# A change to a kernel

A Trainium2 kernel in Tile. Each change is traced through the code before it is run; then its result is given, and at the end why.

## The inputs

From the reference program:

~~~python
kernel_name = 'mk_cond_resid_d1_seqx_r4_d36b50'
def setup_inputs(seed: int=0):
    np.random.seed(seed)
    _w = jnp.asarray
    def _rec_inputs():
        import jax
        import jax.numpy as jnp
        _rk = jax.random.key(seed)
        x = -0.0005207 + 1.001 * jax.random.normal(jax.random.fold_in(_rk, 1), (8, 512, 256), jnp.float32)
        _lenS = 512 - jax.random.randint(jax.random.fold_in(_rk, 7), (8,), 0, max(1, 512 // 4) + 1, jnp.int32)
        _lenS2 = 512 - jax.random.randint(jax.random.fold_in(_rk, 8), (8,), 0, max(1, 512 // 4) + 1, jnp.int32)
        fside_Bx8_0 = jax.random.uniform(jax.random.fold_in(_rk, 11), (8, 8), jnp.float32, 0.0, 0.556406)
        condB_sharedgateprob = jax.random.uniform(jax.random.fold_in(_rk, 12), (8,), jnp.float32, 0.0, 0.794948)
        return (x, fside_Bx8_0, condB_sharedgateprob)
    x, fside_Bx8_0, condB_sharedgateprob = _rec_inputs()
    def _L0_cond_setup():
        import jax, jax.numpy as jnp
        import numpy as np
        E, B, S, D, F = (8, 2, 256, 256, 1024)
        key = jax.random.key(seed)
        ks = jax.random.split(key, 9)
        sc_d = 1.0 / np.sqrt(D)
        sc_f = 1.0 / np.sqrt(F)
        hidden_states = jax.random.normal(ks[0], (B, S, D), dtype=jnp.float32)
        gating_probs = jax.nn.softmax(jax.random.normal(ks[1], (B, E), dtype=jnp.float32), axis=-1)
        shared_gate_prob = jax.nn.sigmoid(jax.random.normal(ks[2], (B, 1), dtype=jnp.float32))
        Wg = jax.random.normal(ks[3], (E, D, F), dtype=jnp.float32) * sc_d
        Wu = jax.random.normal(ks[4], (E, D, F), dtype=jnp.float32) * sc_d
        Wd = jax.random.normal(ks[5], (E, F, D), dtype=jnp.float32) * sc_f
        Sg = jax.random.normal(ks[6], (D, F), dtype=jnp.float32) * sc_d
        Su = jax.random.normal(ks[7], (D, F), dtype=jnp.float32) * sc_d
        Sd = jax.random.normal(ks[8], (F, D), dtype=jnp.float32) * sc_f
        return {'hidden_states': hidden_states, 'gating_probs': gating_probs, 'shared_gate_prob': shared_gate_prob, 'Wg': Wg, 'Wu': Wu, 'Wd': Wd, 'Sg': Sg, 'Su': Su, 'Sd': Sd}
    _L0_cond_all = _L0_cond_setup()
    _L0_cond_in = {k: v for k, v in _L0_cond_all.items() if k in ('Wg', 'Wu', 'Wd', 'Sg', 'Su', 'Sd')}
    del _L0_cond_all
    return {'x': x, 'fside_Bx8_0': fside_Bx8_0, 'condB_sharedgateprob': condB_sharedgateprob, 'L0_cond_Wg': _L0_cond_in['Wg'], 'L0_cond_Wu': _L0_cond_in['Wu'], 'L0_cond_Wd': _L0_cond_in['Wd'], 'L0_cond_Sg': _L0_cond_in['Sg'], 'L0_cond_Su': _L0_cond_in['Su'], 'L0_cond_Sd': _L0_cond_in['Sd']}
~~~

## The kernel

This version passes the check below.

~~~python
from contextlib import ExitStack
import concourse.bass as bass
import concourse.tile as tile
from concourse import mybir
from concourse.bass import ts
from concourse.masks import make_identity
from concourse._compat import with_exitstack
F32 = mybir.dt.float32
AF = mybir.ActivationFunctionType
ALU = mybir.AluOpType
PSUM = bass.MemoryType.PSUM
@with_exitstack
def kernel_body(
    ctx: ExitStack,
    tc: tile.TileContext,
    x: bass.AP,
    gates: bass.AP,
    shared_gate: bass.AP,
    Wg: bass.AP,
    Wu: bass.AP,
    Wd: bass.AP,
    Sg: bass.AP,
    Su: bass.AP,
    Sd: bass.AP,
    out: bass.AP,
):
    nc = tc.nc
    B, S, D = x.shape
    E, _, F = Wg.shape
    P = 128
    NT = S // P
    NE = E + 1
    NI = 4
    GRP = F // (NI * P)
    NH = B // NI
    CI = (0.0, 1.0, -1.0, 2.0)
    PAIRS = ((1, 0), (0, 2), (3, 0), (1, 2), (3, 1), (3, 2))
    STARRED = 3
    OWN = (0, 1, 2, 3)
    const = ctx.enter_context(tc.tile_pool(name="const", bufs=1))
    wpool = ctx.enter_context(tc.tile_pool(name="w", bufs=5))
    atpool = ctx.enter_context(tc.tile_pool(name="at", bufs=3))
    upool = ctx.enter_context(tc.tile_pool(name="u", bufs=3))
    xpool = ctx.enter_context(tc.tile_pool(name="xp", bufs=4))
    vpool = ctx.enter_context(tc.tile_pool(name="v", bufs=3))
    bpool = ctx.enter_context(tc.tile_pool(name="b", bufs=2))
    ppool = ctx.enter_context(tc.tile_pool(name="p", bufs=6))
    ddpool = ctx.enter_context(tc.tile_pool(name="dd", bufs=8))
    hpool = ctx.enter_context(tc.tile_pool(name="h", bufs=11))
    sumpool = ctx.enter_context(tc.tile_pool(name="sum", bufs=8))
    tpool = ctx.enter_context(tc.tile_pool(name="t", bufs=2))
    apool = ctx.enter_context(tc.tile_pool(name="ap", bufs=1))
    zpool = ctx.enter_context(tc.tile_pool(name="z", bufs=6))
    spool = ctx.enter_context(tc.tile_pool(name="s", bufs=4))
    dpool = ctx.enter_context(tc.tile_pool(name="d", bufs=2))
    iopool = ctx.enter_context(tc.tile_pool(name="io", bufs=2))
    dram = ctx.enter_context(
        tc.tile_pool(name="dram", bufs=1, space=bass.MemoryType.DRAM)
    )
    ps_g = ctx.enter_context(tc.tile_pool(name="ps_g", bufs=3, space=PSUM))
    ps_o = ctx.enter_context(tc.tile_pool(name="ps_o", bufs=1, space=PSUM))
    ident = const.tile([P, P], F32, name="ident")
    make_identity(nc, ident)
    gp = nc.gpsimd
    ve = nc.vector
    paced = [False]
    def transfer(to, at):
        ins = nc.sync.dma_start(to, at)
        if paced[0]:
            traced = reversed(nc.cur_bb.bb.instructions)
            product = next(i for i in traced if i.engine == mybir.EngineType.PE)
            tc.add_manual_dep(
                ins.ins, product.name,
                mybir.DependencyInfo(
                    mybir.DependencyClass.NoSync, mybir.DependencyReason.DATA
                ),
            )
    def weights(e):
        return (Wg[e], Wu[e], Wd[e]) if e < E else (Sg, Su, Sd)
    coef = const.tile([P, NE, B], F32, name="coef")
    gt = const.tile([P, B, E], F32, name="gt")
    sgt = const.tile([P, B], F32, name="sgt")
    def load_gates():
        nc.scalar.dma_start(
            gt.rearrange("p b e -> p (b e)"),
            gates.rearrange("b e -> (b e)").partition_broadcast(P),
        )
        nc.scalar.dma_start(sgt, shared_gate.partition_broadcast(P))
    def make_coef():
        rest = const.tile([P, B], F32, name="rest")
        gp.tensor_scalar(rest, sgt, -1.0, 1.0, ALU.mult, ALU.add)
        for e in range(E):
            gp.tensor_tensor(coef[:, e, :], gt[:, :, e], rest, ALU.mult)
        gp.tensor_copy(coef[:, E, :], sgt)
    scratch = {}
    back = {}
    xhub = {}
    xdram = {}
    turned = [False, False]
    po_next = [0]
    held = [False, False]
    def new_po(name, turns=False):
        k = po_next[0]
        if held[k]:
            k = 1 - k
        if not turns:
            po_next[0] = 1 - k
        return ps_o.tile([P, S], F32, tag=f"po{k}", name=name), k
    def turn(bank, blocks):
        for t, block in enumerate(blocks):
            nc.tensor.transpose(bank[:, ts(t, P)], block, ident)
    def load_rows(pool, tag, b):
        rows = []
        for c in range(2):
            if pool is not iopool:
                t = pool.tile([P, 2, D], F32, tag=tag, name=f"xin{b}_{c}")
            elif c == 0:
                both = pool.tile([P, NT, D], F32, tag=tag, name=f"xin{b}")
            if pool is iopool:
                t = both[:, 2 * c : 2 * c + 2]
            transfer(
                t, x[b].rearrange("(p t) d -> p t d", t=NT)[:, 2 * c : 2 * c + 2, :]
            )
            rows.append(t)
        return rows
    def squares(a, b, q):
        return a[b].rearrange("s (k q d) -> q s k d", k=2, d=32)[q]
    def load_turned(to, b):
        at = x[b].rearrange("(c r t) d -> r t c d", r=32, t=NT)
        for k in (1, 0):
            for q in range(4):
                transfer(
                    to[k][ts(q, 32)].rearrange("r (t c d) -> r t c d", t=NT, d=32),
                    at[:, :, :, ts(4 * k + q, 32)],
                )
    def first_products(u, rows):
        xt = xhub[0, 0] = xpool.tile([P, 2, S], F32, tag="x", name="x0_0")
        banks = []
        for k in range(2):
            pt, n = new_po(f"ptx0_0_{k}")
            turned[n] = True
            banks.append(pt)
        for m in range(2):
            u.bank[0, 0, m] = new_bank(u, m, "c00")
        def half(t, c):
            return t.rearrange("d (l t h) -> d l t h", l=4, h=32)[:, :, 2 * c : 2 * c + 2]
        def bring(c, k):
            at = banks[k].rearrange("d (l t h) -> d t h l", l=4, h=32)
            for t in range(2):
                nc.tensor.transpose(at[:, 2 * c + t], rows[c][:, t, ts(k, P)], ident)
            (nc.scalar.copy if k else ve.tensor_copy)(half(xt[:, k], c), half(banks[k], c))
        def product(c, m):
            nc.tensor.matmul(
                half(u.bank[0, 0, m], c), u.raw[0][:, m, 0], half(xt[:, 0], c),
                start=c == 0, stop=True, skip_group_check=True,
            )
        bring(0, 0)
        bring(0, 1)
        product(0, 0)
        bring(1, 0)
        product(0, 1)
        bring(1, 1)
        product(1, 0)
        product(1, 1)
    def turn_x(h, rows):
        for i in range(1, NI):
            xt = xpool.tile([P, 2, S], F32, tag="x", name=f"x{h}_{i}")
            for n_, k in enumerate((1, 0)):
                pt, n = new_po(f"ptx{h}_{i}_{k}")
                at = pt.rearrange("d (l t h) -> d t h l", l=4, h=32)
                for t in range(NT):
                    nc.tensor.transpose(at[:, t], rows[i][t // 2][:, t % 2, ts(k, P)], ident)
                turned[n] = True
                if k == 1:
                    nc.scalar.copy(xt[:, 1], pt)
                else:
                    ve.scalar_tensor_tensor(
                        xt[:, 0], xt[:, 1], -CI[i], pt, ALU.mult, ALU.add
                    )
                if n_ == 1:
                    xhub[h, i] = xt
                yield
    def prepare(h):
        def tile_of(name):
            return iopool.tile([P, 2, S], F32, tag="io", name=f"{name}{h}")
        for i in range(NI):
            to = xdram[h, i] = dram.tile([P, 2, S], F32, tag=f"xd{h}_{i}", name=f"xd{h}_{i}")
            rows = [
                zpool.tile([P, S], F32, tag="z", name=f"xin{i}_{k}_{h}") for k in range(2)
            ]
            load_turned(rows, NI * h + i)
            yield
            yield
            both = tile_of(f"xt{i}_")
            for k in (1, 0):
                ve.transpose(both[:, k], rows[k])
                if k == 0 and CI[i] != 0.0:
                    ve.scalar_tensor_tensor(
                        both[:, 0], both[:, 1], -CI[i], both[:, 0], ALU.mult, ALU.add
                    )
                yield
            yield
            for k in (1, 0):
                transfer(to[:, k], both[:, k])
            yield
        for p, (i, j) in enumerate(PAIRS):
            d = CI[i] - CI[j]
            to = dram.tile([P, 3, S], F32, tag=f"xs{h}_{p}", name=f"xs{h}_{p}")
            at = {}
            for n in (i, j):
                at[n] = tile_of(f"f{p}_{n}_")
                transfer(at[n], xdram[h, n])
            yield
            yield
            v, B_i, B_j = at[i][:, 0], at[i][:, 1], at[j][:, 1]
            gp.tensor_tensor(v, v, at[j][:, 0], ALU.subtract)
            if d != 1.0:
                gp.tensor_scalar(v, v, 1.0 / d, 0.0, ALU.mult, ALU.add)
            yield
            gp.tensor_tensor(B_j, v, B_j, ALU.add)
            yield
            gp.tensor_tensor(B_i, v, B_i, ALU.add)
            yield
            yield
            yield
            for k, made in enumerate((v, B_j, B_i)):
                transfer(to[:, k], made)
            scratch[h, p] = to
            yield
    def load_x(h, i):
        xhub[h, i] = xpool.tile([P, 2, S], F32, tag="x", name=f"x{h}_{i}")
        transfer(xhub[h, i], xdram[h, i])
    def x_difference(u, p):
        i, j = PAIRS[p]
        v = vpool.tile([P, S], F32, tag="v", name=f"v{u.name}_{p}")
        if (u.h, p) not in scratch:
            d = CI[i] - CI[j]
            ve.tensor_sub(v, xhub[u.h, i][:, 0], xhub[u.h, j][:, 0])
            if d != 1.0:
                nc.scalar.mul(v, v, 1.0 / d)
        else:
            transfer(v, scratch[u.h, p][:, 0])
        u.V[p] = v
    def x_sums(u, p):
        i, j = PAIRS[p]
        v = u.V[p]
        b = bpool.tile([P, 2, S], F32, tag="b", name=f"b{u.name}_{p}")
        if (u.h, p) not in scratch:
            ve.tensor_add(b[:, 0], v, xhub[u.h, j][:, 1])
            gp.tensor_tensor(b[:, 1], v, xhub[u.h, i][:, 1], ALU.add)
            scratch[u.h, p] = dram.tile(
                [P, 3, S], F32, tag=f"xs{u.h}_{p}", name=f"xs{u.h}_{p}"
            )
            u.store.append((scratch[u.h, p], v, b))
        else:
            transfer(b, scratch[u.h, p][:, 1:3])
        u.VB[p] = b
    def store_forms(u):
        for to, v, b in u.store:
            transfer(to[:, 0], v)
            transfer(to[:, 1:3], b)
        u.store = []
    def touch_banks():
        banks = [
            pool.tile([P, S], F32, tag=tag, name=f"touch{tag}{k}")
            for pool, tag, n in ((ps_g, "g0", 3), (ps_g, "g1", 3), (ps_o, "po0", 1), (ps_o, "po1", 1))
            for k in range(n)
        ]
        zero = zpool.tile([P, 2 * S], mybir.dt.bfloat16, tag="z", name="zero")[:, :S]
        ve.memset(zero, 0.0)
        warm = const.tile([P, 1], F32, name="warm")
        nc.scalar.activation(warm, ident[:, 0:1], AF.Silu)
        for bank in banks:
            nc.tensor.matmul(bank, zero[:, 0:P], zero, start=True, stop=True)
    class Unit:
        pass
    units = []
    for h in range(NH):
        for e in range(NE):
            for g in range(GRP):
                u = Unit()
                u.n, u.h, u.e, u.g = len(units), h, e, g
                u.opens = e == 0 and g == 0
                u.closes = e == NE - 1 and g == GRP - 1
                u.name = f"{h}_{e}_{g}"
                u.raw, u.at, u.U, u.W, u.V, u.VB = {}, {}, {}, {}, {}, {}
                u.Ps, u.Ds, u.f, u.bank, u.h_ = {}, {}, {}, {}, {}
                u.sg, u.rows, u.cols, u.X, u.store = {}, {}, {}, {}, []
                u.sums = []
                u.ad, u.Ud, u.Wd = {}, {}, {}
                units.append(u)
    def load_w(u, i, queue=transfer):
        if i not in u.raw:
            u.raw[i] = wpool.tile([P, 2, 2, P], F32, tag="w", name=f"w{u.name}_{i}")
        t = u.raw[i]
        known = (u.e, u.g, "at", i) in forms
        for m in range(2):
            block = weights(u.e)[m][:, ts(NI * u.g + i, P)]
            if known:
                queue(t[:, m, 0], block[0:P])
            else:
                queue(t[:, m], block.rearrange("(k p) f -> p k f", p=P))
        if known:
            queue(t[:, :, 1], forms[u.e, u.g, "at", i])
    forms = {}
    def keep_form(u, name, p, tile_):
        if u.h:
            return
        at = dram.tile(
            list(tile_.shape), F32, tag=f"f{name}{u.name}{p}", name=f"f{name}{u.name}_{p}"
        )
        forms[u.e, u.g, name, p] = at
        lag = 10 if name in ("ad", "Ud") else 4
        made.append((clock[0] + lag, at, tile_))
        made.sort(key=lambda m: m[0])
    made = []
    clock = [0]
    def store_made():
        clock[0] += 1
        while made and made[0][0] <= clock[0]:
            _, to, tile_ = made.pop(0)
            transfer(to, tile_)
    def known_form(u, name, p, tile_):
        if u.h == 0 or (u.e, u.g, name, p) not in forms:
            return False
        transfer(tile_, forms[u.e, u.g, name, p])
        return True
    def make_at(u, i):
        raw = u.raw[i]
        if CI[i] == 0.0 or u.h:
            u.at[i] = raw[:, :, 1]
            return
        t = atpool.tile([P, 2, P], F32, tag="at", name=f"at{u.name}_{i}")
        at_of(t, CI[i], raw[:, :, 0], raw[:, :, 1])
        u.at[i] = t
        keep_form(u, "at", i, t)
    def at_of(t, c, a, A):
        if c == -1.0:
            gp.tensor_tensor(t, A, a, ALU.subtract)
        else:
            gp.tensor_tensor(t, a, A, ALU.add)
            if c == 2.0:
                gp.tensor_tensor(t, t, a, ALU.add)
    def w_difference(u, p):
        i, j = PAIRS[p]
        U = upool.tile([P, 2, P], F32, tag="u", name=f"u{u.name}_{p}")
        u.U[p] = U
        if not known_form(u, "U", p, U):
            gp.tensor_tensor(U, u.at[i], u.at[j], ALU.subtract)
            keep_form(u, "U", p, U)
    def w_sums(u, p):
        i, j = PAIRS[p]
        d = CI[i] - CI[j]
        W = bpool.tile([P, 2, 2, P], F32, tag="wb", name=f"wb{u.name}_{p}")
        u.W[p] = W
        if known_form(u, "W", p, W):
            return
        a = [u.raw[k][:, :, 0] for k in (i, j)]
        if d != 1.0:
            for r in range(2):
                nc.scalar.mul(W[:, r], a[r], d)
                a[r] = W[:, r]
        gp.tensor_tensor(W[:, 0], u.U[p], a[0], ALU.subtract)
        gp.tensor_tensor(W[:, 1], a[1], u.U[p], ALU.subtract)
        keep_form(u, "W", p, W)
    def load_d(u):
        t = dpool.tile([P, NI, D], F32, tag="wd", name=f"wd{u.name}")
        r0 = NI * u.g * P
        transfer(
            t, weights(u.e)[2][r0 : r0 + NI * P].rearrange("(c p) d -> p c d", p=P)
        )
        u.raw_d = t
    def make_ad(u):
        a, A = u.raw_d[:, :, 0:P], u.raw_d[:, :, P : 2 * P]
        t = dpool.tile([P, NI - 1, P], F32, tag="ad", name=f"ad{u.name}")
        known = known_form(u, "ad", 0, t)
        for i in range(NI):
            u.ad[i] = A[:, i]
            if CI[i] != 0.0:
                u.ad[i] = t[:, i - 1]
                if not known:
                    at_of(u.ad[i], CI[i], a[:, i], A[:, i])
        if known:
            return
        keep_form(u, "ad", 0, t)
        u.a2 = dpool.tile([P, NI, P], F32, tag="a2", name=f"a2{u.name}", bufs=1)
        gp.tensor_scalar(u.a2, a, 2.0, 0.0, ALU.mult, ALU.add)
    def d_forms(u, p):
        i, j = PAIRS[p]
        lo, hi = min(i, j), max(i, j)
        made = upool.tile([P, 3, P], F32, tag="ud", name=f"ud{u.name}_{p}", bufs=6)
        U, W = made[:, 0], made[:, 1:3]
        u.Ud[p] = U
        u.Wd[p] = {lo: W[:, 0], hi: W[:, 1]}
        if known_form(u, "Ud", p, made):
            return
        gp.tensor_tensor(U, u.ad[i], u.ad[j], ALU.subtract)
        at, d = U.unsqueeze(1).to_broadcast([P, 2, P]), CI[i] - CI[j]
        for c, a in ((2.0, u.a2), (1.0, u.raw_d)):
            if d >= c:
                gp.tensor_tensor(W, at, a[:, lo : hi + 1 : hi - lo, 0:P], ALU.subtract)
                at, d = W, d - c
        keep_form(u, "Ud", p, made)
    def new_bank(u, m, name, spare=False):
        if spare and u.n == 0:
            turned[m] = False
            return ps_o.tile([P, S], F32, tag=f"po{m}", name=f"{name}{m}_{u.name}")
        return ps_g.tile([P, S], F32, tag=f"g{m}", name=f"{name}{m}_{u.name}")
    def finish(u, m, i, j, bank):
        if m == 0:
            s = spool.tile([P, S], F32, tag="sg", name=f"sg{i}{j}_{u.name}")
            nc.scalar.activation(s, bank, AF.Silu)
            u.sg[i, j] = s
        else:
            b = NI * u.h + j
            t = hpool.tile([P, S], F32, tag="h", name=f"h{i}{j}_{u.name}")
            ve.scalar_tensor_tensor(
                t, u.sg[i, j], coef[:, u.e, b : b + 1], bank, ALU.mult, ALU.mult
            )
            u.h_[i, j] = t
    def P_step(u, i, m):
        if (i, i, m) not in u.bank:
            bank = u.bank[i, i, m] = new_bank(u, m, f"c{i}{i}", i == 3)
            nc.tensor.matmul(
                bank, u.raw[i][:, m, 0], xhub[u.h, i][:, 0], start=True, stop=True
            )
        bank = u.bank[i, i, m]
        if i < 3:
            t = ppool.tile([P, S], F32, tag="p", name=f"P{i}{m}_{u.name}")
            nc.scalar.copy(t, bank)
            u.Ps[i, m] = t
        for p, (k, j) in enumerate(PAIRS):
            if max(k, j) == i and not plain(u, p):
                o = u.Ps[min(k, j), m]
                t = o
                if i < 3:
                    t = zpool.tile([P, S], F32, tag="z", name=f"f{k}{j}{m}_{u.name}")
                if k == i:
                    ve.tensor_sub(t, o, bank)
                else:
                    ve.tensor_sub(t, bank, o)
                u.f[p, m] = t
    def Q_step(u, i, m):
        bank = u.bank[i, i, m]
        nc.tensor.matmul(
            bank, u.at[i][:, m], xhub[u.h, i][:, 1],
            start=False, stop=True, skip_group_check=True,
        )
        t = ddpool.tile([P, S], F32, tag="dd", name=f"D{i}{m}_{u.name}")
        u.Ds[i, m] = t
        if u.n == 0 and m == 1:
            nc.scalar.copy(t, bank)
        finish(u, m, i, i, bank)
        if u.n or m == 0:
            nc.scalar.copy(t, bank)
    def seed(u, p):
        if plain(u, p):
            return
        i, j = PAIRS[p]
        for m in range(2):
            u.bank[j, i, m] = new_bank(u, m, f"c{j}{i}")
            nc.scalar.copy(u.bank[j, i, m], u.f[p, m])
    def plain(u, p):
        return u.n == 0 and p == 0
    def plain_weights(u, p):
        u.T = {}
        for i, j in (PAIRS[p], PAIRS[p][::-1]):
            a, A = u.raw[i][:, :, 0], u.raw[i][:, :, 1]
            u.T[i, j] = A
            if CI[j] != 0.0:
                u.T[i, j] = upool.tile([P, 2, P], F32, tag="u", name=f"t{u.name}_{i}{j}")
                at_of(u.T[i, j], CI[j], a, A)
    def plain_step(u, i, j, m, last):
        if (i, j, m) not in u.bank:
            u.bank[i, j, m] = new_bank(u, m, f"c{i}{j}")
        bank = u.bank[i, j, m]
        nc.tensor.matmul(
            bank,
            u.T[i, j][:, m] if last else u.raw[i][:, m, 0],
            xhub[u.h, j][:, 1 if last else 0],
            start=not last, stop=True, skip_group_check=last,
        )
        if last:
            finish(u, m, i, j, bank)
    def R1_step(u, p, m):
        i, j = PAIRS[p]
        if plain(u, p):
            plain_step(u, j, i, m, False)
            return
        bank = u.bank[j, i, m]
        nc.tensor.matmul(
            bank, u.U[p][:, m], u.V[p], start=False, stop=True, skip_group_check=True
        )
        other = new_bank(u, m, f"c{i}{j}")
        u.bank[i, j, m] = other
        ve.tensor_sub(other, u.Ds[j, m], bank)
    def R_step(u, p, m, r):
        i, j = PAIRS[p] if r == 0 else PAIRS[p][::-1]
        bank = u.bank[i, j, m]
        nc.tensor.matmul(
            bank, u.W[p][:, r, m], u.VB[p][:, r],
            start=False, stop=True, skip_group_check=True,
        )
        if r == 1:
            ve.tensor_add(bank, bank, u.Ds[j, m])
        finish(u, m, i, j, bank)
    def h_sums(u, p):
        i, j = PAIRS[p]
        if not starred(u, p):
            return
        u.X[p] = tpool.tile([P, S], F32, tag="t", name=f"X{p}_{u.name}")
        ve.tensor_sub(u.X[p], u.h_[j, i], u.h_[i, j])
        for k, l in ((i, j), (j, i)):
            for which, n in (("rows", k), ("cols", l)):
                u.sums.append((which, n, (k, l)))
    def add_sum(u):
        which, n, at = u.sums.pop(0)
        sums = getattr(u, which)
        first = n not in sums
        if first:
            sums[n] = sumpool.tile([P, S], F32, tag="sum", name=f"{which}{n}_{u.name}")
        gp.tensor_tensor(sums[n], u.h_[n, n] if first else sums[n], u.h_[at], ALU.add)
    def flush_sums(u, which, n):
        while any(w == which and k == n for w, k, _ in u.sums):
            add_sum(u)
    def starred(u, p):
        return u.n + 1 < len(units) or p < STARRED
    def closes(u, p):
        return ending(u) and starred(u, p) or u.n + 2 == len(units) and p >= STARRED
    def ending(u):
        return u.closes and u.h + 1 == NH
    kept = {}
    def keep(u, acc, *keys):
        for key in keys:
            if key in acc:
                kept[key] = dram.tile(
                    [P, S], F32, tag=f"kept{key[0]}{key[1]}", name=f"kept{key[0]}{key[1]}"
                )
                transfer(kept[key], acc[key])
    def down(u, acc):
        opened = u.closes and u.h + 1 < NH
        def tile_of(key):
            acc[key] = apool.tile(
                [P, S], F32, tag=f"acc{key[0]}{key[1]}", name=f"acc{key[0]}{key[1]}_{u.h}"
            )
            return acc[key]
        def put(key, bank, s):
            if key not in acc:
                if s == 1.0:
                    nc.scalar.copy(tile_of(key), bank)
                else:
                    nc.scalar.mul(tile_of(key), bank, s)
            elif s == 1.0:
                ve.tensor_add(acc[key], bank, acc[key])
            elif s == -1.0:
                ve.tensor_sub(acc[key], acc[key], bank)
            else:
                ve.scalar_tensor_tensor(acc[key], bank, s, acc[key], ALU.mult, ALU.add)
        def seeded(key, w, b):
            po, k = new_po(f"{key[0]}{key[1]}_{u.name}")
            full = key in acc and not turned[k]
            turned[k] = False
            if full:
                nc.scalar.copy(po, acc[key])
            nc.tensor.matmul(
                po, w, b, start=not full, stop=True, skip_group_check=full
            )
            return po, full
        def carried(key, w, b):
            po, full = seeded(key, w, b)
            if full:
                nc.scalar.copy(acc[key], po)
            else:
                put(key, po, 1.0)
            return po if full else acc[key]
        def single(key, w, b):
            po, k = new_po(f"{key[0]}{key[1]}_{u.name}")
            turned[k] = False
            nc.tensor.matmul(po, w, b, start=True, stop=True)
            return po, k
        late = []
        def close_late():
            while late:
                p, i, j, d = late.pop(0)
                V = acc["V", p]
                if d == 1.0:
                    gp.tensor_tensor(acc["b", i], acc["b", i], V, ALU.add)
                    gp.tensor_tensor(acc["b", j], acc["b", j], V, ALU.subtract)
                else:
                    put(("b", i), V, 1.0 / d)
                    put(("b", j), V, -1.0 / d)
        def pair(p):
            i, j = PAIRS[p]
            d = CI[i] - CI[j]
            A, k = single(("r", p), u.Wd[p][i], u.h_[i, j])
            put(("B", j), A, 1.0)
            held[k] = True
            close_late()
            yield
            args = u.Wd[p][j], u.h_[j, i]
            if p in OWN and not closes(u, p):
                carried(("S", p), *args)
            else:
                if p in OWN:
                    o, full = seeded(("S", p), *args)
                    if not full:
                        ve.tensor_add(o, o, acc["S", p])
                else:
                    o, _ = single(("s", p), *args)
                put(("B", i), o, -1.0)
                put(("V", p), o, -1.0)
            yield
            nc.tensor.matmul(
                A, u.Ud[p], u.X[p], start=False, stop=True, skip_group_check=True
            )
            put(("V", p), A, 1.0)
            if closes(u, p):
                late.append((p, i, j, d))
            held[k] = False
            po_next[0] = 1 - k
            if opened:
                keep(u, acc, ("V", p), ("S", p))
            yield
        if u.n + 1 < len(units):
            order = (0, 1, 2, 3, 4, "p0", "q0", 5, "q1", "p1", "q2", "p2", "q3", "p3")
        else:
            order = (0, 1, 2, "q1", "q2", "p1", "q0", "p2", "q3", "p0", "p3")
        done = {}
        for what in order:
            if isinstance(what, int):
                yield from pair(what)
                continue
            close_late()
            i = int(what[1])
            if what[0] == "p":
                flush_sums(u, "rows", i)
                done[what] = carried(("b", i), u.raw_d[:, i, 0:P], u.rows[i])
            else:
                flush_sums(u, "cols", i)
                po, _ = single(("q", i), u.ad[i], u.cols[i])
                put(("B", i), po, 1.0)
                done[what] = po
            if opened:
                keep(u, acc, ("b" if what[0] == "p" else "B", i))
            if ending(u) and f"p{i}" in done and f"q{i}" in done:
                if CI[i] != 0.0:
                    put(("B", i), done[f"p{i}"], -CI[i])
                for r in (0, 1):
                    ends[u.h, i, r] = acc["bB"[r], i]
            yield
    def load_back(h, i):
        if (h, i) not in back:
            xr = iopool.tile([P, S // 32, 2, 32], F32, tag="io", name=f"xr{h}_{i}")
            for q in range(4):
                transfer(xr[ts(q, 32)], squares(x, NI * h + i, q))
            back[h, i] = xr
        return back[h, i]
    def turn_back(h, i, r):
        b = NI * h + i
        block = ends.pop((h, i, r))
        pt, n = new_po(f"pto{b}_{r}")
        turned[n] = True
        turn(pt, [block[:, ts(t, P)] for t in range(NT)])
        pt = pt.rearrange("p (t d) -> p t d", t=NT)
        for c, xr in enumerate(last_rows[i]):
            part = xr[:, :, ts(r, P)]
            ve.tensor_add(part, pt[:, 2 * c : 2 * c + 2], part)
    def close_rows(h):
        def pair_of(name):
            return iopool.tile([P, 2, S], F32, tag="io", name=f"{name}_{h}")
        for i in range(NI):
            y = pair_of(f"y{i}")
            for r in range(2):
                transfer(y[:, r], kept["bB"[r], i])
            yield
            for p, (k, j) in enumerate(PAIRS):
                if i not in (k, j):
                    continue
                s = (1.0 if i == k else -1.0) / (CI[k] - CI[j])
                vs = pair_of(f"vs{i}_{p}")
                transfer(vs[:, 0], kept["V", p])
                if p in OWN:
                    transfer(vs[:, 1], kept["S", p])
                yield
                yield
                if p in OWN:
                    ve.tensor_sub(vs[:, 0], vs[:, 0], vs[:, 1])
                    if i == k:
                        ve.tensor_sub(y[:, 1], y[:, 1], vs[:, 1])
                    yield
                ve.scalar_tensor_tensor(y[:, 0], vs[:, 0], s, y[:, 0], ALU.mult, ALU.add)
                yield
            if CI[i] != 0.0:
                ve.scalar_tensor_tensor(
                    y[:, 1], y[:, 0], -CI[i], y[:, 1], ALU.mult, ALU.add
                )
            xr = load_back(h, i)
            yield
            yield
            for r in range(2):
                t = zpool.tile([P, S], F32, tag="z", name=f"to{i}_{r}_{h}")
                ve.transpose(t, y[:, r])
                ve.tensor_add(
                    xr[:, :, r], t.rearrange("p (c d) -> p c d", d=32), xr[:, :, r]
                )
                yield
            for q in range(4):
                transfer(squares(out, NI * h + i, q), xr[ts(q, 32)])
            yield
    last_rows = {}
    tails = {}
    def tail_banks(j, pools):
        tails[j] = [
            pool.tile([P, 2, D], F32, tag=tag, name=f"tail{j}_{c}")
            for c, (pool, tag) in enumerate(pools)
        ]
    def tail(u, i, j, first):
        for t in range(NT):
            bank = tails[j][t // 2][:, t % 2]
            nc.tensor.matmul(
                bank, u.h_[i, j][:, ts(t, P)], u.raw_d[:, i],
                start=first and t % 2 == 0, stop=True, skip_group_check=True,
            )
    def store_rows(j):
        b = NI * (NH - 1) + j
        for c, xr in enumerate(last_rows[j]):
            for t in (0, 1) if j == NI - 1 and c == 1 else (slice(0, 2),):
                if j in tails:
                    ve.tensor_add(xr[:, t], tails[j][c][:, t], xr[:, t])
                at = out[b].rearrange("(p c t) d -> p c t d", c=2, t=2)[:, c]
                transfer(at[:, t], xr[:, t])
    HUB_STEPS = [
        (what[0], int(what[1]), int(what[2]))
        for what in "Q00 Q01 P10 P11 P20 P21 Q10 Q11 Q20 Q21 P30 P31 R00 Q30 R01 Q31".split()
    ]
    def gate_up(u, nxt):
        def differences(p):
            x_difference(u, p)
            w_difference(u, p)
        def sums(p):
            x_sums(u, p)
            w_sums(u, p)
        if plain(u, 0):
            plain_weights(u, 0)
        for p, make in ((0, w_difference), (0, w_sums), (1, w_difference), (1, w_sums)):
            if not plain(u, p):
                make(u, p)
        if u.n:
            make_at(u, 3)
        w_difference(u, 2)
        ahead = ((0, x_difference), (0, x_sums), (1, x_difference), (1, x_sums), (2, x_difference))
        if u.n:
            for p, make in ahead:
                make(u, p)
        step = 0
        for kind, i, m in HUB_STEPS:
            if (kind, i, m) == ("P", 3, 0) and u.n or (kind, i, m) == ("Q", 1, 0) and u.n == 0:
                seed(u, 0)
            if (kind, i, m) == ("P", 3, 0) and u.n == 0:
                seed(u, 1)
            if kind == "Q":
                Q_step(u, i, m)
            elif kind == "P":
                P_step(u, i, m)
                if u.n == 0 and m == 1 and i in (1, 3):
                    for p, make in ahead[:2] if i == 1 else ahead[2:]:
                        if not plain(u, p):
                            make(u, p)
            else:
                R1_step(u, 0, m)
            step += 1
            store_made()
            if step == 2 and u.n:
                make_ad(u)
            if step in (3, 5, 7, 9, 11, 13) and u.n:
                d_forms(u, (step - 3) // 2)
            yield
        if u.n == 0:
            make_ad(u)
            for p in range(len(PAIRS)):
                d_forms(u, p)
        for p in range(len(PAIRS)):
            last = p + 1 == len(PAIRS)
            if p + 3 < len(PAIRS):
                differences(p + 3)
            if nxt is not None:
                if 1 <= p < 5:
                    load_w(nxt, p - 1)
                if 2 <= p < 5:
                    make_at(nxt, p - 2)
            store_forms(u)
            if p == 5 and nxt is not None:
                load_d(nxt)
            if not last and u.n:
                seed(u, p + 1)
            for m in range(2):
                if not last:
                    R1_step(u, p + 1, m)
                elif nxt is not None:
                    P_step(nxt, 0, m)
                yield
                for r in range(2):
                    if plain(u, p):
                        i, j = PAIRS[p]
                        if r == 0:
                            plain_step(u, j, i, m, True)
                        else:
                            plain_step(u, i, j, m, False)
                            yield
                            plain_step(u, i, j, m, True)
                    else:
                        R_step(u, p, m, r)
                    store_made()
                    if m == 1 and r == 1:
                        h_sums(u, p)
                        if u.n == 0 and p + 2 < len(PAIRS):
                            seed(u, p + 2)
                        if p + 2 < len(PAIRS):
                            sums(p + 2)
                    yield
    HUB = "GGD" * 8
    BLOCK = "GGDGGDGGD"
    ORDER = HUB + BLOCK * 6
    FIRST = "TGGTGGTGG" + "G" * 18 + BLOCK * 5
    LAST = (
        HUB + BLOCK * 4 + "GDGDGDGDGDGD" + "GDGDBGBXGBBGBBGBB" + "SXXXXXSSS"
    )
    ENDS = [(1, 0), (1, 1), (2, 0), (2, 1), (0, 0), (0, 1), (3, 0), (3, 1)]
    TAILS = [
        (1, 3, ((ps_g, "g0"), (ps_g, "g1"))),
        (1, 2, ((ps_g, "g0"), (ps_g, "g0"))),
        (2, 1, ((ps_o, "po0"), (ps_o, "po1"))),
        (3, 1, None),
        (3, 2, None),
        (2, 3, None),
    ]
    STORES = [0, 1, 2, 3]
    TAKE = 22
    ends = {}
    AHEAD_AT = (8, 11, 14, 17, 20)
    CLOSE_AT = (5, 8, 11, 14, 17, 20, 23)
    HAND = {mybir.EngineType.PE, mybir.EngineType.Pool}
    by_hand = ExitStack()
    by_hand.enter_context(
        tc.manual_schedule(engines=HAND | {mybir.EngineType.Activation})
    )
    load_w(units[0], 0, nc.scalar.dma_start)
    load_gates()
    touch_banks()
    loaded = []
    for i in range(NI):
        loaded.append(load_rows(hpool, "h", i))
        if i:
            load_w(units[0], i)
    turning = turn_x(0, loaded)
    first_products(units[0], loaded[0])
    for m in range(2):
        P_step(units[0], 0, m)
    load_d(units[0])
    make_coef()
    for i in range(NI):
        make_at(units[0], i)
    behind, acc, ahead, closing = iter(()), {}, prepare(1), close_rows(0)
    for u in units:
        final = u.closes
        nxt = units[u.n + 1] if u.n + 1 < len(units) else None
        g = gate_up(u, nxt)
        nG = nD = 0
        for what in FIRST if u.n == 0 else LAST if nxt is None else ORDER:
            if what == "G":
                if nG == TAKE:
                    for _ in behind:
                        pass
                    if u.opens:
                        acc = {}
                    behind = down(u, acc)
                if final and nxt is not None and nG in (18, 21, 24, 27):
                    load_x(u.h + 1, (nG - 18) // 3)
                if nxt is None and nG == 40:
                    for i in range(NI):
                        last_rows[i] = load_rows(
                            *((zpool, "z") if i < 3 else (iopool, "io")), NI * u.h + i
                        )
                if nG > TAKE and nG % 2 == 0 or nxt is None:
                    for _ in range(2 if nxt is None else 1):
                        if u.sums:
                            add_sum(u)
                for _ in range(2 if u.n and units[u.n - 1].opens else 1):
                    if nG < TAKE and u.n and units[u.n - 1].sums:
                        add_sum(units[u.n - 1])
                next(g)
                nG += 1
            elif what == "T":
                for _ in range(2):
                    next(turning, None)
            elif what == "B":
                turn_back(u.h, *ENDS.pop(0))
            elif what == "X":
                i, j, pools = TAILS.pop(0)
                if pools:
                    tail_banks(j, pools)
                tail(u, i, j, bool(pools))
            elif what == "S":
                store_rows(STORES.pop(0))
            else:
                next(behind, None)
                nD += 1
                if u.n >= 2 and nD in AHEAD_AT:
                    next(ahead, None)
                if u.h and u.n % (NE * GRP) >= 2 and nD in CLOSE_AT and nxt is not None:
                    next(closing, None)
        for _ in g:
            pass
        if u.closes:
            for _ in ahead:
                pass
        if u.n + 2 == len(units):
            for _ in closing:
                pass
        if u.n == 0:
            paced[0] = True
            by_hand.close()
            by_hand.enter_context(tc.manual_schedule(engines=HAND))
        for _ in turning:
            pass
    by_hand.close()
_INS = [
    "x",
    "fside_Bx8_0",
    "condB_sharedgateprob",
    "L0_cond_Wg",
    "L0_cond_Wu",
    "L0_cond_Wd",
    "L0_cond_Sg",
    "L0_cond_Su",
    "L0_cond_Sd",
]
_OUTS = [((8, 512, 256), "float32")]
def kernel(**inputs):
    import numpy as _np
    import concourse.bacc as _bacc
    import concourse.tile as _tile
    from concourse import mybir as _mybir
    from concourse.bass_utils import run_bass_kernel_spmd as _run
    nc = _bacc.Bacc("TRN2", target_bir_lowering=False, num_devices=1)
    arrays, args = {}, []
    for name in _INS:
        a = _np.ascontiguousarray(inputs[name])
        arrays[f"in_{name}_dram"] = a
        args.append(nc.dram_tensor(f"in_{name}_dram", a.shape, _mybir.dt.from_np(a.dtype), kind="ExternalInput").ap())
    for i, (shape, dtype) in enumerate(_OUTS):
        dt = _mybir.dt.from_np(_np.dtype(dtype))
        args.append(nc.dram_tensor(f"out_{i}_dram", shape, dt, kind="ExternalOutput").ap())
    with _tile.TileContext(nc) as tc:
        kernel_body(tc, *args)
    r = _run(nc, [arrays], core_ids=[0])
    got = tuple(r.results[0][f"out_{i}_dram"] for i in range(len(_OUTS)))
    return got[0]
~~~

## The check

Each version is built for the chip and then run in the instruction-level simulator with its race detector on. The run must end, and the outputs must be finite and agree with the reference within bounds. A version can fail by a data race, a semaphore race, a deadlock, NaN or inf, wrong values, a read of memory that it has not written, or a refusal by the build. The simulator fills memory that was never written with NaN and refuses most reads of bytes that still belong to an earlier tile. Tile gives a tile its slot at its first write; tiles of one tag take their slots in the order in which the code first writes them, while other ready work may be reordered; a deadlock over slots is found when the kernel is built. The race detector takes semaphore waits and drains, with what follows from them, as order. Queue order serves between TensorE's matmuls and transposes, except in the row-tile case below; on another engine it does not order a compute instruction's write after an earlier compute instruction's read, whatever the distance. It also counts as data races, when nothing orders them, two engines on one PSUM bank and 32-partition quadrant, reads included; two matmuls from different row tiles of one tiling mode into one bank and quadrant; and two Pool instructions in which different Q7 cores both read or both write the same 16 partitions, the cores being counted from each operand's start partition. A wait on an engine's compute instruction covers its earlier compute instructions. Most reads of SBUF or PSUM bytes last written under another tensor's name are refused, padding included.

## Change 1, to the kernel above

~~~diff
--- before.py
+++ after.py
@@ -214,13 +214,12 @@
             yield
             v, B_i, B_j = at[i][:, 0], at[i][:, 1], at[j][:, 1]
             gp.tensor_tensor(v, v, at[j][:, 0], ALU.subtract)
-            if d != 1.0:
-                gp.tensor_scalar(v, v, 1.0 / d, 0.0, ALU.mult, ALU.add)
-            yield
-            gp.tensor_tensor(B_j, v, B_j, ALU.add)
-            yield
-            gp.tensor_tensor(B_i, v, B_i, ALU.add)
-            yield
+            yield
+            for B_n in (B_j, B_i):
+                if d != 1.0:
+                    gp.tensor_scalar(B_n, B_n, d, 0.0, ALU.mult, ALU.add)
+                gp.tensor_tensor(B_n, v, B_n, ALU.add)
+                yield
             yield
             yield
             for k, made in enumerate((v, B_j, B_i)):
@@ -234,10 +233,7 @@
         i, j = PAIRS[p]
         v = vpool.tile([P, S], F32, tag="v", name=f"v{u.name}_{p}")
         if (u.h, p) not in scratch:
-            d = CI[i] - CI[j]
             ve.tensor_sub(v, xhub[u.h, i][:, 0], xhub[u.h, j][:, 0])
-            if d != 1.0:
-                nc.scalar.mul(v, v, 1.0 / d)
         else:
             transfer(v, scratch[u.h, p][:, 0])
         u.V[p] = v
@@ -246,8 +242,15 @@
         v = u.V[p]
         b = bpool.tile([P, 2, S], F32, tag="b", name=f"b{u.name}_{p}")
         if (u.h, p) not in scratch:
-            ve.tensor_add(b[:, 0], v, xhub[u.h, j][:, 1])
-            gp.tensor_tensor(b[:, 1], v, xhub[u.h, i][:, 1], ALU.add)
+            d = CI[i] - CI[j]
+            B_i, B_j = xhub[u.h, i][:, 1], xhub[u.h, j][:, 1]
+            if d == 1.0:
+                ve.tensor_add(b[:, 0], v, B_j)
+            else:
+                ve.scalar_tensor_tensor(b[:, 0], B_j, d, v, ALU.mult, ALU.add)
+                nc.scalar.mul(b[:, 1], B_i, d)
+                B_i = b[:, 1]
+            gp.tensor_tensor(b[:, 1], v, B_i, ALU.add)
             scratch[u.h, p] = dram.tile(
                 [P, 3, S], F32, tag=f"xs{u.h}_{p}", name=f"xs{u.h}_{p}"
             )
@@ -287,7 +290,7 @@
                 u.Ps, u.Ds, u.f, u.bank, u.h_ = {}, {}, {}, {}, {}
                 u.sg, u.rows, u.cols, u.X, u.store = {}, {}, {}, {}, []
                 u.sums = []
-                u.ad, u.Ud, u.Wd = {}, {}, {}
+                u.ad, u.Ud, u.Wd, u.form = {}, {}, {}, {}
                 units.append(u)
     def load_w(u, i, queue=transfer):
         if i not in u.raw:
@@ -347,21 +350,17 @@
         u.U[p] = U
         if not known_form(u, "U", p, U):
             gp.tensor_tensor(U, u.at[i], u.at[j], ALU.subtract)
+            if CI[i] - CI[j] != 1.0:
+                nc.scalar.mul(U, U, 1.0 / (CI[i] - CI[j]))
             keep_form(u, "U", p, U)
     def w_sums(u, p):
         i, j = PAIRS[p]
-        d = CI[i] - CI[j]
         W = bpool.tile([P, 2, 2, P], F32, tag="wb", name=f"wb{u.name}_{p}")
         u.W[p] = W
         if known_form(u, "W", p, W):
             return
-        a = [u.raw[k][:, :, 0] for k in (i, j)]
-        if d != 1.0:
-            for r in range(2):
-                nc.scalar.mul(W[:, r], a[r], d)
-                a[r] = W[:, r]
-        gp.tensor_tensor(W[:, 0], u.U[p], a[0], ALU.subtract)
-        gp.tensor_tensor(W[:, 1], a[1], u.U[p], ALU.subtract)
+        gp.tensor_tensor(W[:, 0], u.U[p], u.raw[i][:, :, 0], ALU.subtract)
+        gp.tensor_tensor(W[:, 1], u.raw[j][:, :, 0], u.U[p], ALU.subtract)
         keep_form(u, "W", p, W)
     def load_d(u):
         t = dpool.tile([P, NI, D], F32, tag="wd", name=f"wd{u.name}")
@@ -383,24 +382,31 @@
         if known:
             return
         keep_form(u, "ad", 0, t)
-        u.a2 = dpool.tile([P, NI, P], F32, tag="a2", name=f"a2{u.name}", bufs=1)
-        gp.tensor_scalar(u.a2, a, 2.0, 0.0, ALU.mult, ALU.add)
-    def d_forms(u, p):
+    def d_difference(u, p):
         i, j = PAIRS[p]
         lo, hi = min(i, j), max(i, j)
-        made = upool.tile([P, 3, P], F32, tag="ud", name=f"ud{u.name}_{p}", bufs=6)
-        U, W = made[:, 0], made[:, 1:3]
-        u.Ud[p] = U
-        u.Wd[p] = {lo: W[:, 0], hi: W[:, 1]}
+        made = u.form[p] = upool.tile(
+            [P, 3, P], F32, tag="ud", name=f"ud{u.name}_{p}", bufs=6
+        )
+        u.Ud[p] = made[:, 0]
+        u.Wd[p] = {lo: made[:, 1], hi: made[:, 2]}
         if known_form(u, "Ud", p, made):
             return
-        gp.tensor_tensor(U, u.ad[i], u.ad[j], ALU.subtract)
-        at, d = U.unsqueeze(1).to_broadcast([P, 2, P]), CI[i] - CI[j]
-        for c, a in ((2.0, u.a2), (1.0, u.raw_d)):
-            if d >= c:
-                gp.tensor_tensor(W, at, a[:, lo : hi + 1 : hi - lo, 0:P], ALU.subtract)
-                at, d = W, d - c
-        keep_form(u, "Ud", p, made)
+        gp.tensor_tensor(u.Ud[p], u.ad[i], u.ad[j], ALU.subtract)
+        if CI[i] - CI[j] != 1.0:
+            nc.scalar.mul(u.Ud[p], u.Ud[p], 1.0 / (CI[i] - CI[j]))
+    def d_sums(u, p):
+        if u.h and (u.e, u.g, "Ud", p) in forms:
+            return
+        i, j = PAIRS[p]
+        lo, hi = min(i, j), max(i, j)
+        gp.tensor_tensor(
+            u.form[p][:, 1:3],
+            u.Ud[p].unsqueeze(1).to_broadcast([P, 2, P]),
+            u.raw_d[:, lo : hi + 1 : hi - lo, 0:P],
+            ALU.subtract,
+        )
+        keep_form(u, "Ud", p, u.form[p])
     def new_bank(u, m, name, spare=False):
         if spare and u.n == 0:
             turned[m] = False
@@ -587,13 +593,13 @@
                     gp.tensor_tensor(acc["b", i], acc["b", i], V, ALU.add)
                     gp.tensor_tensor(acc["b", j], acc["b", j], V, ALU.subtract)
                 else:
-                    put(("b", i), V, 1.0 / d)
-                    put(("b", j), V, -1.0 / d)
+                    put(("b", i), V, 1.0)
+                    put(("b", j), V, -1.0)
         def pair(p):
             i, j = PAIRS[p]
             d = CI[i] - CI[j]
             A, k = single(("r", p), u.Wd[p][i], u.h_[i, j])
-            put(("B", j), A, 1.0)
+            put(("B", j), A, d)
             held[k] = True
             close_late()
             yield
@@ -607,7 +613,7 @@
                         ve.tensor_add(o, o, acc["S", p])
                 else:
                     o, _ = single(("s", p), *args)
-                put(("B", i), o, -1.0)
+                put(("B", i), o, -d)
                 put(("V", p), o, -1.0)
             yield
             nc.tensor.matmul(
@@ -676,7 +682,7 @@
             for p, (k, j) in enumerate(PAIRS):
                 if i not in (k, j):
                     continue
-                s = (1.0 if i == k else -1.0) / (CI[k] - CI[j])
+                s, d = 1.0 if i == k else -1.0, CI[k] - CI[j]
                 vs = pair_of(f"vs{i}_{p}")
                 transfer(vs[:, 0], kept["V", p])
                 if p in OWN:
@@ -686,7 +692,9 @@
                 if p in OWN:
                     ve.tensor_sub(vs[:, 0], vs[:, 0], vs[:, 1])
                     if i == k:
-                        ve.tensor_sub(y[:, 1], y[:, 1], vs[:, 1])
+                        ve.scalar_tensor_tensor(
+                            y[:, 1], vs[:, 1], -d, y[:, 1], ALU.mult, ALU.add
+                        )
                     yield
                 ve.scalar_tensor_tensor(y[:, 0], vs[:, 0], s, y[:, 0], ALU.mult, ALU.add)
                 yield
@@ -773,12 +781,16 @@
             if step == 2 and u.n:
                 make_ad(u)
             if step in (3, 5, 7, 9, 11, 13) and u.n:
-                d_forms(u, (step - 3) // 2)
+                d_difference(u, (step - 3) // 2)
+            if step in (4, 6, 8, 10, 12, 14) and u.n:
+                d_sums(u, (step - 4) // 2)
             yield
         if u.n == 0:
             make_ad(u)
             for p in range(len(PAIRS)):
-                d_forms(u, p)
+                d_difference(u, p)
+            for p in range(len(PAIRS)):
+                d_sums(u, p)
         for p in range(len(PAIRS)):
             last = p + 1 == len(PAIRS)
             if p + 3 < len(PAIRS):
~~~

### Trace

1. Hunks in order.
 - `prepare`: v stays unscaled; `B_n` is scaled by d in place on Pool, then v is added (tag "io").
 - `x_difference`: the ACT scaling of v (tag "v") goes.
 - `x_sums`: b becomes v + d·B, through VectorE, ACT and Pool (tag "b").
 - `Unit`: new dict `u.form`.
 - `w_difference`: a new ACT `nc.scalar.mul(U, U, 1/d)` on tag "u", 3 slots.
 - `w_sums`: two ACT muls go; W (tag "wb") is made from raw.
 - `make_ad`: `u.a2` goes. `d_forms` splits into `d_difference` (with an ACT mul) and `d_sums` (tag "ud", 6 slots).
 - `close_late`, `pair`, `close_rows`: the factors 1/d and d move.
 - `gate_up`: calls `d_difference` at odd steps 3 to 13 and `d_sums` at even steps 4 to 14; unit 0 runs two loops.

2. Algebra of the hub. `CI = (0, 1, -1, 2)` gives d = 1, 1, 2, 2, 1, 3 over `PAIRS`. Before: v = Δx/d, U = Δat, b = v + B, W = ±(U − d·a). After: v = Δx, U = Δat/d, b = v + d·B, W = ±(U − a). U·v is unchanged, and W·b is (W/d)·(d·b), unchanged. `prepare` stores v, B_j, B_i with the same scaling as `x_sums`, so both sources of `scratch` agree.

3. Algebra of `down`. Ud and Wd are both divided by d. `put(("B", j), A, d)` and `put(("B", i), o, -d)` restore B; V and S keep 1/d, so the late `put(("b", i), V, 1.0)` is right. In `close_rows`, s is ±1 on V − S, and y[:, 1] takes −d·S. For pair (3,2), d = 3 and the old two subtractions made U − 3a, three times the new U − a. The values agree.

4. Does `d_sums` read anything unwritten? `d_difference` writes `made[:, 0]` one step before, or `known_form` loads the whole tile, in which case `d_sums` returns on the same condition, `(u.e, u.g, "Ud", p) in forms`. For h = 0 the condition is false both times, so all three thirds are written before `keep_form`. Step 14 precedes the 16 hub steps' end, so all six run.

5. Operands: the ACT muls read and write SBUF fp32 over 128 partitions; the Pool operands are SBUF only; `put` with PSUM has one PSUM input. All legal.

6. Engine order. `tc.manual_schedule(engines=HAND | {mybir.EngineType.Activation})` holds until `by_hand.close()` after unit 0. So PE, Pool and ACT follow the written order throughout unit 0. Any new ACT instruction there stands in front of all later ACT work, the Silus that empty PSUM included. Question: does a new mul wait on Pool work that in turn waits on a later ACT instruction?

7. The unit 0 muls on Ud: tag "ud" has 6 slots for 6 tiles, and its Pool inputs come from `load_d`. No slot wait, so these close.

8. The unit 0 muls on U. Tag "u" in written order: `plain_weights` makes one tile, t01, since T[1,0] with CI[0] = 0 uses A itself; then U1 (`w_difference` p = 1), U2 (p = 2). Those fill 3 slots. U2 has d = 2: its Pool subtract reads at[3] and at[0], made beforehand, and its slot is free, so that mul proceeds.

9. The fourth tile is U3, from `differences(p + 3)` at p = 0. Its pair is (1, 2), d = 2, so `nc.scalar.mul(U, U, 1/d)` follows the Pool subtract; h = 0, so `known_form` is false. The subtract is the first write of U3 and needs a release of t01, U1 or U2. Last PE uses:
 - t01: `plain_step(u, 0, 1, 1, True)` at p = 0, m = 1.
 - U1: `R1_step(u, 1, 1)` at p = 0, m = 1.
 - U2: `R1_step(u, 2, 1)`, at p = 1.
So U3 waits until PE reaches m = 1 of p = 0.

10. What must PE pass before that? In order after `differences(3)`: R1 of pair 1 at m = 0, plain (0,1) m = 0 last, plain (1,0) m = 0 first, plain (1,0) m = 0 last, then R1 of pair 1 at m = 1. Count tag "g0", 3 slots, after the touch tiles:
 - #1 c00, emptied at Q00.
 - #2 c11, emptied at Q10.
 - #3 c22, emptied at Q20.
 - c33 is `spare` and lies in ps_o.
 - #4 c20, by `seed(u, 1)` before P30, in place of c00.
 - #5 c01, at R00 by `plain_step(..., False)`, in place of c11.
 - #6 c02, `other` in `R1_step(u, 1, 0)`, in place of c22.
 - #7 c10, at `plain_step(u, 1, 0, 0, False)`.
When #7 is first written, c20, c01 and c02 hold all slots. c20 and c02 are finished only in `R_step` at p = 1. c01 is finished at p = 0, r = 0, by `nc.scalar.activation(s, bank, AF.Silu)` in `finish`.

11. That Silu is written after `differences(3)`, so on ACT it stands behind the mul of U3. The circle: the mul of U3 waits for the Pool subtract; the subtract waits for a "u" slot; the earliest release needs PE at `R1_step(u, 1, 1)`; PE stands before it at the first matmul into c10; c10 waits for c01; c01 waits for the Silu; the Silu waits behind the mul of U3.

12. Could an existing ACT instruction have closed the same circle before? The removed `nc.scalar.mul(v, v, 1.0 / d)` stood at that place, but v1, v2 and v3 are the first three "v" tiles (pair 0 is plain and skipped), so its slot was free. The Pool subtract of U3 waited before too, with no ACT instruction behind it. The old W muls came in `sums`, after m = 1, r = 1. So the circle arises with the new mul.

13. Weighing: values, operands and first writes hold up. The circle in step 11 turns on the written order of ACT and PE in unit 0 and on 3-slot tags, independent of timing. Forecast: a deadlock over slots in unit 0, met while the kernel is built, before any value is computed. The remaining doubt is whether the hand schedule holds ACT strictly to the written order.

Verdict before the run: it deadlocks (chance of passing: 7 in 100).

### Result

The version deadlocked.

~~~text
DeadlockException: Deadlock detected!
Tile w0_0_1_1_521 (needed by I-522, InstDMACopy from kernel.py::68) is waiting for a slot of tag 'w' of pool 'w' (bufs=5); all of that tag's slots are held by w0_0_0_0_124, w0_0_0_1_157, w0_0_0_2_164, w0_0_0_3_171, w0_0_1_0_456.
Tile v0_0_0_4_451 (needed by I-452, InstTensorTensor from kernel.py::236) is waiting for a slot of tag 'v' of pool 'v' (bufs=3); all of that tag's slots are held by v0_0_0_1_348, v0_0_0_2_354, v0_0_0_3_403.
Tile b0_0_0_3_501 (needed by I-502, InstTensorScalarPtr from kernel.py::250) is waiting for a slot of tag 'b' of pool 'b' (bufs=2); all of that tag's slots are held by b0_0_0_1_350, b0_0_0_2_440.
Tile c100_0_0_0_417 (needed by I-418, InstMatmult from kernel.py::483) is waiting for a slot of tag 'g0' of pool 'ps_g' (bufs=3); all of that tag's slots are held by c010_0_0_0_356, c020_0_0_0_412, c200_0_0_0_334.
Tile u0_0_0_3_405 (needed by I-406, InstTensorTensor from kernel.py::352) is waiting for a slot of tag 'u' of pool 'u' (bufs=3); all of that tag's slots are held by t0_0_0_01_235, u0_0_0_1_237, u0_0_0_2_244.
If the tiles on a line above must be live at the same time, raise bufs= for their tag or give some of them another tag.
  line 966, in kernel: with _tile.TileContext(nc) as tc:
~~~

## Trying a fix

Step 11 found this circle. The message shows its parts: `u0_0_0_3_405` waits for slots of tag 'u' held by `t0_0_0_01_235`, `u0_0_0_1_237` and `u0_0_0_2_244`, and `c100_0_0_0_417` waits while `c010_0_0_0_356` holds a 'g0' slot. Scaling U on Pool keeps that wait off ACT.

~~~diff
--- before.py
+++ after.py
@@ -352,5 +352,5 @@
             gp.tensor_tensor(U, u.at[i], u.at[j], ALU.subtract)
             if CI[i] - CI[j] != 1.0:
-                nc.scalar.mul(U, U, 1.0 / (CI[i] - CI[j]))
+                gp.tensor_scalar(U, U, 1.0 / (CI[i] - CI[j]), 0.0, ALU.mult, ALU.add)
             keep_form(u, "U", p, U)
     def w_sums(u, p):
~~~

The scaling stands directly behind the Pool subtract that already waited for the slot, so the Silu of c01 no longer waits for U3. Values and the new scheme stay. The ACT muls in `d_difference` have six slots for six tiles, and those in `x_sums` follow the PE uses that release tag "b". The remaining risk is a hidden slot wait or race among the other moved ACT and Pool instructions. Chance of passing: 88 in 100.

The patched version passed the check.

The run confirms that with the U scaling on Pool the build ends and the check passes; the patched version was not run on a chip. The patch cures the fault for the check and keeps the change's algebra; it gives up only the use of ACT for this scaling. The ACT mul in `d_difference` also stands in ACT's written order in unit 0; it passed as it is, so no second place had to be mended.

## Why change 1 failed

The rule is in the code: an instruction on an engine kept in written order holds back everything written behind it on that engine, so its wait for a slot must not need one of those. Here the new mul inherited the wait of the Pool subtract. In the passing kernel the same subtract waited on Pool with no ACT instruction behind it, and the ACT mul on v had a free slot.

On a chip. The build stops while the instructions are being ordered, so no program exists and nothing reaches a chip.

The trace in hindsight. Steps 8 to 11 decided it and hold: the three "u" slots, the three "g0" slots, and the Silu of c01 behind the new mul on ACT. The message prints exactly these two lists of holders. Step 12 rightly told the new mul from the removed mul on v. The doubt left in step 13, whether the hand schedule holds ACT to written order, is settled in effect: without that order the Silu could have gone first, and the patched version passes with only that mul moved off ACT. The trace named no second fault, and none showed.

To carry over. When a change adds an instruction to an engine whose order is kept by hand, find which pool slot its input waits for, and check that no later instruction on that same engine is needed to free that slot.
